# A change to a kernel

A Trainium2 kernel in Tile for eight cores. Each change is traced through the code before it is run; then its result is given, and at the end why.

## The inputs

From the reference program:

~~~python
kernel_name = 'mk_adaln_d2_jaxref_r4_4a64d1'
~~~

The reference program's inputs, by name, type and shape, before any split over the cores:

~~~text
L0_attn_x: bfloat16 [4, 2048, 256]
L0_attn_W_qk: bfloat16 [512, 256]
L0_attn_b_qk: bfloat16 [512]
L0_attn_lepe_w: bfloat16 [256, 1, 3]
L0_attn_lepe_b: bfloat16 [256]
L0_ffn_Win: bfloat16 [256, 64]
L0_ffn_bin_: bfloat16 [64]
L0_ffn_W1: bfloat16 [64, 16]
L0_ffn_b1: bfloat16 [64, 16]
L0_ffn_W2: bfloat16 [64, 16]
L0_ffn_b2: bfloat16 [64]
L0_ffn_Wout: bfloat16 [64, 256]
L0_ffn_bout: bfloat16 [256]
L0_c: bfloat16 [4, 256]
L0_wmod: bfloat16 [256, 1536]
L1_attn_Wq: bfloat16 [256, 256]
L1_attn_Wk: bfloat16 [256, 256]
L1_attn_Wv: bfloat16 [256, 256]
L1_attn_Wp: bfloat16 [256, 256]
L1_attn_bp: bfloat16 [256]
L1_ffn_w_gate: bfloat16 [704, 256]
L1_ffn_w_up: bfloat16 [704, 256]
L1_ffn_w_down: bfloat16 [256, 704]
L1_c: bfloat16 [4, 256]
L1_wmod: bfloat16 [256, 1536]
~~~

## The kernel

This version passes the check below.

~~~python
import concourse.bass as bass
import concourse.tile as tile
from concourse import mybir
from concourse.libnrt import (
    PhysicalAddress,
    get_dma_mask_from_physical,
    logical_to_physical_core_id,
)
from concourse.kernels.custom_comms.operand import DstId, remote_transfer
dt = mybir.dt
AF = mybir.ActivationFunctionType
ALU = mybir.AluOpType
AX = mybir.AxisListType
F32, F32R, BF16, F16, I32 = dt.float32, dt.float32r, dt.bfloat16, dt.float16, dt.int32
NODE = 128
CHIP = [list(range(8))]
SHIFT = 70.0
TWO22 = 1.5 * 4194304.0
def input_shard_spec():
    b = ("core_a", "core_b")
    return {
        "L0_attn_x": (b, "hbm", None),
        "L0_c": (b, None),
        "L1_c": (b, None),
    }
def phys_ids(slot):
    return [logical_to_physical_core_id(lg, slot, trn_type="TRN2") for lg in range(NODE)]
def peer_of(arm, rank_of):
    phys = phys_ids(arm.node_id_4 & 1)
    me_l = phys.index(arm.pa.phys)
    me_r = me_l % 8
    to_r = rank_of(me_r)
    pd = phys[me_l - me_r + to_r]
    mask = get_dma_mask_from_physical(arm.pa.phys, pd)
    pa = PhysicalAddress.from_phys(pd)
    return me_r, DstId(rid=pa.rid, pnc=pa.pnc), mask
def p2p(tc, name, src, dst_of, rank_of, acquire, n_from, nsend=16):
    same = phys_ids(0) == phys_ids(1)
    with tc.collective(replica_groups=CHIP, shared_outs=[acquire], sems=1, stream=name) as cc:
        for arm in tc.SwitchCoreId([mybir.EngineType.Pool], n=NODE if same else 4 * NODE):
            me, to, mask = peer_of(arm, rank_of)
            eng = [e for e in range(16) if mask >> e & 1][:nsend]
            assert len(eng) == nsend, (me, mask)
            cc.remote_dma_fused([
                remote_transfer(
                    dst_ids=[to], dma_engine_mask=sum(1 << e for e in eng),
                    remote_sem=cc.sems[0].sem, src=src, dst=dst_of(me),
                )
            ])
            if n_from(me):
                cc.wait_inc(cc.sems[0], n_from(me) * nsend, acquire=[acquire])
def kernel(tc, ins, outs):
    nc = tc.nc
    V, S, G, T = nc.vector, nc.scalar, nc.gpsimd, nc.tensor
    out = outs[0]
    xin = ins["L0_attn_x"]
    PSUM = bass.MemoryType.PSUM
    NT = 8
    cp_cm = tc.tile_pool(name="const", bufs=1)
    cp = cp_cm.__enter__()
    l0_cm = tc.tile_pool(name="l0", bufs=1)
    l0 = l0_cm.__enter__()
    xb = cp.tile([128, NT, 256], BF16, name="xb")
    for i in range(4):
        nc.sync.dma_start(out=xb[:, 2 * i:2 * i + 2, :], in_=xin[0, 256 * i:256 * (i + 1), :].rearrange("(t p) c -> p t c", p=128))
    wqk0 = l0.tile([128, 4, 256], BF16, name="wqk0")
    nc.scalar.dma_start(out=wqk0[:], in_=ins["L0_attn_W_qk"][:, :].rearrange("(t p) c -> p t c", p=128))
    c2 = l0.tile([2, 2, 128], BF16, name="c2")
    nc.scalar.dma_start(out=c2[0:2, 0, :], in_=ins["L0_c"][0, :].rearrange("(k p) -> k p", p=128))
    nc.scalar.dma_start(out=c2[0:2, 1, :], in_=ins["L1_c"][0, :].rearrange("(k p) -> k p", p=128))
    wm = []
    for l in range(2):
        w = l0.tile([128, 2, 1536], BF16, name=f"wm{l}", tag="wm")
        nc.gpsimd.dma_start(out=w[:], in_=ins[f"L{l}_wmod"][:, :].rearrange("(k p) c -> p k c", p=128))
        wm.append(w)
    wl1 = {}
    for n in ("q", "k", "v", "p"):
        w = l0.tile([128, 2, 256], BF16, name=f"w{n}")
        nc.scalar.dma_start(out=w[:], in_=ins[f"L1_attn_W{n}"][:, :].rearrange("(t p) c -> p t c", p=128))
        wl1[n] = w
    win = l0.tile([128, 2, 64], BF16, name="win")
    nc.scalar.dma_start(out=win[:], in_=ins["L0_ffn_Win"][:, :].rearrange("(k p) m -> p k m", p=128))
    rows = l0.tile([10, 128], BF16, name="rows")
    nc.scalar.dma_start(out=rows[0:4, :], in_=ins["L0_attn_b_qk"][:].rearrange("(k p) -> k p", p=128))
    nc.scalar.dma_start(out=rows[4:6, :], in_=ins["L0_attn_lepe_b"][:].rearrange("(k p) -> k p", p=128))
    nc.scalar.dma_start(out=rows[6:8, :], in_=ins["L0_ffn_bout"][:].rearrange("(k p) -> k p", p=128))
    nc.scalar.dma_start(out=rows[8:10, :], in_=ins["L1_attn_bp"][:].rearrange("(k p) -> k p", p=128))
    lw = l0.tile([128, 2, 3], BF16, name="lw")
    nc.sync.dma_start(out=lw[:], in_=ins["L0_attn_lepe_w"][:, 0, :].rearrange("(k p) t -> p k t", p=128))
    r24 = l0.tile([24, 128], BF16, name="r24")
    for i, n in enumerate(("W1", "b1", "W2")):
        nc.sync.dma_start(out=r24[8 * i:8 * i + 8, :], in_=ins[f"L0_ffn_{n}"][:, :].rearrange("(j m) h -> j (m h)", m=8))
    w1d = l0.tile([128, 16], BF16, name="w1d")
    nc.sync.dma_start(out=w1d[0:64, :], in_=ins["L0_ffn_W1"][:, :])
    nc.sync.dma_start(out=w1d[64:128, :], in_=ins["L0_ffn_W1"][:, :])
    bin2 = l0.tile([128, 1], BF16, name="bin2")
    nc.sync.dma_start(out=bin2[0:64, :], in_=ins["L0_ffn_bin_"][:].rearrange("(p o) -> p o", o=1))
    nc.sync.dma_start(out=bin2[64:128, :], in_=ins["L0_ffn_bin_"][:].rearrange("(p o) -> p o", o=1))
    woutp = l0.tile([128, 256], BF16, name="woutp")
    b2p = l0.tile([128, 1], BF16, name="b2p")
    V.memset(woutp[:], 0.0)
    V.memset(b2p[:], 0.0)
    for c in range(4):
        nc.sync.dma_start(out=woutp[32 * c:32 * c + 16, :], in_=ins["L0_ffn_Wout"][16 * c:16 * c + 16, :])
        nc.sync.dma_start(out=b2p[32 * c:32 * c + 16, :], in_=ins["L0_ffn_b2"][16 * c:16 * c + 16].rearrange("(p o) -> p o", o=1))
    wgu = []
    for n in ("gate", "up"):
        w = cp.tile([128, 6, 256], BF16, name=f"w{n}")
        V.memset(w[:, 5, :], 0.0)
        nc.gpsimd.dma_start(out=w[:, 0:5, :], in_=ins[f"L1_ffn_w_{n}"][0:640, :].rearrange("(t p) c -> p t c", p=128))
        nc.gpsimd.dma_start(out=w[0:64, 5, :], in_=ins[f"L1_ffn_w_{n}"][640:704, :])
        wgu.append(w)
    wdn = cp.tile([128, 2, 704], BF16, name="wdn")
    nc.gpsimd.dma_start(out=wdn[:], in_=ins["L1_ffn_w_down"][:, :].rearrange("(t p) c -> p t c", p=128))
    idf = cp.tile([128, 128], F32, name="idf")
    V.memset(idf[:], 1.0)
    G.affine_select(out=idf[:], in_=idf[:], pattern=[[-1, 128]], compare_op=ALU.is_equal, fill=0.0, base=0, channel_multiplier=1)
    idb = cp.tile([128, 128], BF16, name="idb")
    V.tensor_copy(out=idb[:], in_=idf[:])
    mask8 = cp.tile([128, 8], F32, name="mask8")
    V.memset(mask8[:], 1.0)
    G.affine_select(out=mask8[:], in_=mask8[:], pattern=[[-16, 8]], compare_op=ALU.is_ge, fill=0.0, base=0, channel_multiplier=1)
    G.affine_select(out=mask8[:], in_=mask8[:], pattern=[[16, 8]], compare_op=ALU.is_ge, fill=0.0, base=15, channel_multiplier=-1)
    ones = cp.tile([128, 128], F32, name="ones")
    V.memset(ones[:], 1.0)
    sel = cp.tile([128, 4, 32], F32, name="sel")
    V.memset(sel[:], 1.0)
    G.affine_select(out=sel[:], in_=sel[:], pattern=[[-32, 4], [0, 32]], compare_op=ALU.is_equal, fill=0.0, base=-16, channel_multiplier=1)
    nlo = cp.tile([128, 1], F32, name="nlo")
    V.memset(nlo[:], -1.0)
    G.affine_select(out=nlo[:], in_=nlo[:], pattern=[[0, 1]], compare_op=ALU.is_ge, fill=0.0, base=-64, channel_multiplier=1)
    nshift = cp.tile([128, 1], F32, name="nshift")
    V.memset(nshift[:], -SHIFT)
    par = cp.tile([128, 8, 2], F32, name="par")
    V.memset(par[:], 0.0)
    for i in range(8):
        V.memset(par[:, i, 1 - i % 2:2 - i % 2], 1.0)
    fl = cp.tile([128, 2], F32, name="fl")
    pid = nc.vector.partition_id()
    V.tensor_copy(out=fl[:], in_=par[:, bass.ds(pid, 1), :].rearrange("p a b -> p (a b)"))
    def rsqrt(out_ap, var_ap, pool, n):
        v = pool.tile([128, n], F32, name="rs_v")
        y = pool.tile([128, n], F32, name="rs_y")
        t = pool.tile([128, n], F32, name="rs_t")
        V.tensor_scalar(out=v[:], in0=var_ap, scalar1=1e-5, scalar2=None, op0=ALU.add)
        V.tensor_scalar(out=y[:].bitcast(I32), in0=v[:].bitcast(I32), scalar1=1, scalar2=None, op0=ALU.logical_shift_right)
        V.tensor_scalar(out=y[:].bitcast(I32), in0=y[:].bitcast(I32), scalar1=-1.0, scalar2=float(0x5F3759DF), op0=ALU.mult, op1=ALU.add)
        for it in range(3):
            V.tensor_tensor(out=t[:], in0=y[:], in1=y[:], op=ALU.mult)
            V.tensor_tensor(out=t[:], in0=t[:], in1=v[:], op=ALU.mult)
            V.tensor_scalar(out=t[:], in0=t[:], scalar1=-0.5, scalar2=1.5, op0=ALU.mult, op1=ALU.add)
            V.tensor_tensor(out=out_ap if it == 2 else y[:], in0=y[:], in1=t[:], op=ALU.mult)
    def ln_params(views, pool, P=128):
        n = len(views)
        st = pool.tile([128, n, 6], F32, name="ln_st")
        mv = pool.tile([128, n, 2], F32, name="ln_mv")
        r = pool.tile([128, n], F32, name="ln_r")
        m = pool.tile([128, n], F32, name="ln_m")
        for i, x_ in enumerate(views):
            V.bn_stats(out=st[:, i, :], in_=x_)
            V.bn_aggr(out=mv[:, i, :], in_=st[:, i, :])
        rsqrt(r[:], mv[:, :, 1], pool, n)
        V.scalar_tensor_tensor(out=m[:], in0=mv[:, :, 0], scalar=-1.0, in1=r[:], op0=ALU.mult, op1=ALU.mult)
        return r, m
    def quant(pool, x_, o_, nb, post, tiny=False):
        n = nb * 16
        xv = x_.rearrange("p (b k) -> p b k", k=16)
        am = pool.tile([128, nb], F32, name=f"q_am{nb}")
        V.tensor_reduce(out=am[:], in_=xv, axis=AX.X, op=ALU.max, apply_absolute_value=True)
        V.tensor_scalar(out=am[:], in0=am[:], scalar1=1.0 / 6.0, scalar2=1e-12, op0=ALU.mult, op1=ALU.max)
        inv = pool.tile([128, nb], F32, name=f"q_inv{nb}")
        V.reciprocal(out=inv[:], in_=am[:])
        xn = pool.tile([128, n], F32, name=f"q_xn{nb}", tag="q_xn")
        V.tensor_scalar(out=inv[:], in0=inv[:], scalar1=1.0 - 2.0 ** -23, scalar2=None, op0=ALU.mult)
        V.tensor_tensor(out=xn[:].rearrange("p (b k) -> p b k", k=16), in0=xv, in1=inv[:].unsqueeze(2).to_broadcast([128, nb, 16]), op=ALU.mult)
        mg = pool.tile([128, n], F32, name=f"q_mg{nb}", tag="q_mg")
        V.tensor_scalar(out=mg[:].bitcast(I32), in0=xn[:].bitcast(I32), scalar1=0x7F800000, scalar2=None, op0=ALU.bitwise_and)
        V.tensor_scalar(out=mg[:], in0=mg[:], scalar1=1.0, scalar2=TWO22, op0=ALU.max, op1=ALU.mult)
        V.tensor_tensor(out=xn[:], in0=xn[:], in1=mg[:], op=ALU.add)
        V.tensor_tensor(out=xn[:], in0=xn[:], in1=mg[:], op=ALU.subtract)
        if post != 1.0:
            V.tensor_scalar(out=am[:], in0=am[:], scalar1=post, scalar2=None, op0=ALU.mult)
        V.tensor_tensor(out=o_.rearrange("p (b k) -> p b k", k=16), in0=xn[:].rearrange("p (b k) -> p b k", k=16), in1=am[:].unsqueeze(2).to_broadcast([128, nb, 16]), op=ALU.mult)
    def signclamp(pool, ap, n):
        a = pool.tile([128, n], F32, name=f"sc{n}")
        V.tensor_scalar(out=a[:], in0=ap, scalar1=-1.0, scalar2=None, op0=ALU.mult)
        V.tensor_tensor(out=a[:], in0=a[:], in1=ap, op=ALU.max)
        V.tensor_scalar(out=a[:], in0=a[:], scalar1=0.25, scalar2=None, op0=ALU.max)
        s = pool.tile([128, n], F32, name=f"ss{n}")
        V.tensor_scalar(out=s[:], in0=ap, scalar1=0.0, scalar2=2.0, op0=ALU.is_ge, op1=ALU.mult)
        V.scalar_tensor_tensor(out=ap, in0=s[:], scalar=-1.0, in1=a[:], op0=ALU.add, op1=ALU.mult)
    xres = cp.tile([128, NT, 256], F32, name="xres")
    KT = cp.tile([128, 4, 2048], F16, name="KT")
    VT = cp.tile([128, 16, 16, 17], F32, name="VT")
    G.memset(VT[:, :, :, 16:17], 1.0)
    modB = [cp.tile([128, 6, 256], F32, name=f"modB{l}") for l in range(2)]
    WqP = l0.tile([128, 2, 16, 2, 16], BF16, name="WqP")
    WkP = l0.tile([128, 2, 16, 2, 16], BF16, name="WkP")
    WvT = l0.tile([128, 2, 256], BF16, name="WvT")
    WpT = cp.tile([128, 4, 256], F32, name="WpT")
    QA = cp.tile([128, 4, 1024], F16, name="QA")
    QB = cp.tile([128, 4, 1024], F16, name="QB")
    nlor = cp.tile([128, 1], F32, name="nlor")
    V.tensor_reduce(out=nlor[:], in_=idf[:].rearrange("p (r u d) -> p r u d", u=2, d=16)[:, :, 1, :], axis=AX.XY, op=ALU.add, negate=True)
    w2_cm = tc.tile_pool(name="wk", bufs=2)
    wk = w2_cm.__enter__()
    ps_cm = tc.tile_pool(name="ps", bufs=2, space=PSUM)
    ps = ps_cm.__enter__()
    modC = []
    for l in range(2):
        pc = ps.tile([128, 512], F32, name="pA")
        pcb = pc[:].bitcast(BF16)
        T.transpose(pcb[:, 0:2], c2[0:2, l, :], idb[0:2, 0:2])
        sc = wk.tile([128, 2], F32, name="sc")
        V.tensor_copy(out=sc[:], in_=pcb[:, 0:2])
        th = wk.tile([128, 2], F32, name="th")
        S.activation(th[:], sc[:], AF.Tanh, scale=0.5)
        V.tensor_scalar(out=th[:], in0=th[:], scalar1=1.0, scalar2=0.5, op0=ALU.add, op1=ALU.mult)
        V.tensor_tensor(out=sc[:], in0=sc[:], in1=th[:], op=ALU.mult)
        hl = wk.tile([128, 2, 2], BF16, name="hl")
        V.tensor_copy(out=hl[:, 0, :], in_=sc[:])
        V.tensor_tensor(out=hl[:, 1, :], in0=sc[:], in1=hl[:, 0, :], op=ALU.subtract)
        rep = wk.tile([128, 2, 2, 128], BF16, name="rep")
        V.tensor_copy(out=rep[:], in_=hl[:].unsqueeze(3).to_broadcast([128, 2, 2, 128]))
        for j in range(3):
            pm = ps.tile([128, 512], F32, name="pA")
            n = 0
            for k in range(2):
                for h in range(2):
                    T.matmul(pm[:], rep[:, h, k, :], wm[l][:, k, 512 * j:512 * j + 512], start=(n == 0), stop=(n == 3))
                    n += 1
            S.copy(out=modB[l][:, 2 * j:2 * j + 2, :].rearrange("p a b -> p (a b)"), in_=pm[:])
        for i in (2, 5):
            signclamp(wk, modB[l][:, i, :], 256)
        for i in (1, 4):
            V.tensor_scalar(out=modB[l][:, i, :], in0=modB[l][:, i, :], scalar1=1.0, scalar2=None, op0=ALU.add)
        mc = cp.tile([128, 6, 2], F32, name=f"modC{l}")
        pm = ps.tile([128, 512], F32, name="pA")
        for i in range(6):
            for k in range(2):
                T.transpose(pm[:, 2 * i + k:2 * i + k + 1], modB[l][0:1, i, 128 * k:128 * k + 128], idf[0:1, 0:1])
        V.tensor_copy(out=mc[:].rearrange("p a b -> p (a b)"), in_=pm[:, 0:12])
        modC.append(mc)
    SA, CA, GA, SB, CB, GB = range(6)
    def wtrans(dst_fn, src, nt, eng=None):
        for t in range(nt):
            for k in range(2):
                pw = ps.tile([128, 512], F32, name="pA")
                pwb = pw[:].bitcast(BF16)
                T.transpose(pwb[:, 0:128], src[:, t, 128 * k:128 * k + 128], idb[:])
                dst_fn(k, t, pwb[:, 0:128])
    WqkT = l0.tile([128, 2, 512], F32, name="WqkT")
    wtrans(lambda k, t, p: V.tensor_copy(out=WqkT[:, k, 128 * t:128 * t + 128], in_=p), wqk0, 4)
    pr = ps.tile([128, 512], F32, name="pA")
    prb = pr[:].bitcast(BF16)
    T.transpose(prb[:, 0:10], rows[:], idb[0:10, 0:10])
    T.transpose(prb[:, 16:40], r24[:], idb[0:24, 0:24])
    colC = cp.tile([128, 40], F32, name="colC")
    V.tensor_copy(out=colC[:, 0:10], in_=prb[:, 0:10])
    V.tensor_copy(out=colC[:, 16:40], in_=prb[:, 16:40])
    bkB = l0.tile([128, 256], F32, name="bkB")
    lbB = l0.tile([128, 256], F32, name="lbB")
    boB = l0.tile([128, 256], F32, name="boB")
    bpB = l0.tile([128, 256], F32, name="bpB")
    def rowbcast(dst, i0):
        pb = ps.tile([128, 512], F32, name="pA")
        for k in range(2):
            dg = wk.tile([128, 128], F32, name="dg")
            V.tensor_scalar(out=dg[:], in0=idf[:], scalar1=colC[:, i0 + k:i0 + k + 1], scalar2=None, op0=ALU.mult)
            T.matmul(pb[:, 128 * k:128 * k + 128], ones[:], dg[:], start=True, stop=True)
        V.tensor_copy(out=dst[:], in_=pb[:, 0:256])
    rowbcast(bkB, 2)
    rowbcast(lbB, 4)
    rowbcast(boB, 6)
    rowbcast(bpB, 8)
    V.tensor_tensor(out=lbB[:], in0=lbB[:], in1=modB[0][:, GA, :], op=ALU.mult)
    V.tensor_tensor(out=boB[:], in0=boB[:], in1=modB[0][:, GB, :], op=ALU.mult)
    V.tensor_tensor(out=bpB[:], in0=bpB[:], in1=modB[1][:, GA, :], op=ALU.mult)
    lwf = l0.tile([128, 2, 3], F32, name="lwf")
    V.tensor_tensor(out=lwf[:], in0=lw[:], in1=modC[0][:, GA, :].unsqueeze(2).to_broadcast([128, 2, 3]), op=ALU.mult)
    cdg = l0.tile([128, 2, 3, 128], F32, name="cdg")
    for k in range(2):
        for t in range(3):
            V.tensor_scalar(out=cdg[:, k, t, :], in0=idf[:], scalar1=lwf[:, k, t:t + 1], scalar2=None, op0=ALU.mult)
    winD = l0.tile([128, 2, 2, 64], F32, name="winD")
    V.tensor_copy(out=winD[:], in_=win[:].unsqueeze(2).to_broadcast([128, 2, 2, 64]))
    m64 = wk.tile([128, 64], F32, name="m64")
    V.tensor_tensor(out=m64[:], in0=idf[:, 0:64], in1=idf[:, 64:128], op=ALU.add)
    Wex = l0.tile([128, 64, 16], F32R, name="Wex")
    V.tensor_tensor(out=Wex[:], in0=m64[:].unsqueeze(2).to_broadcast([128, 64, 16]), in1=w1d[:].unsqueeze(1).to_broadcast([128, 64, 16]), op=ALU.mult)
    Wct = l0.tile([128, 8, 32], F32, name="Wct")
    V.memset(Wct[:], 0.0)
    for j in range(8):
        o = 8 * (j % 2)
        V.tensor_scalar(out=Wct[:, j, o:o + 8], in0=mask8[:], scalar1=colC[:, 32 + j:33 + j], scalar2=None, op0=ALU.mult)
    binf = l0.tile([128, 1], F32, name="binf")
    V.tensor_copy(out=binf[:], in_=bin2[:])
    b2f = l0.tile([128, 1], F32, name="b2f")
    V.tensor_copy(out=b2f[:], in_=b2p[:])
    WoG = l0.tile([128, 256], F32, name="WoG")
    V.tensor_tensor(out=WoG[:], in0=woutp[:], in1=modB[0][:, GB, :], op=ALU.mult)
    def dup(w):
        def f(k, t, p):
            V.tensor_copy(out=w[:, k, 8 * t:8 * t + 8, :, :], in_=p.rearrange("p (r d) -> p r d", d=16).unsqueeze(2).to_broadcast([128, 8, 2, 16]))
        return f
    wtrans(dup(WqP), wl1["q"], 2)
    wtrans(dup(WkP), wl1["k"], 2)
    wtrans(lambda k, t, p: V.tensor_copy(out=WvT[:, k, 128 * t:128 * t + 128], in_=p), wl1["v"], 2)
    wpp = l0.tile([128, 2, 16, 32], BF16, name="wpp")
    V.memset(wpp[:], 0.0)
    for t in range(2):
        V.tensor_copy(out=wpp[:, t, :, 0:16], in_=wl1["p"][:, t, :].rearrange("p (r d) -> p r d", d=16))
    for t in range(2):
        for g in range(4):
            pw = ps.tile([128, 512], F32, name="pA")
            pwb = pw[:].bitcast(BF16)
            T.transpose(pwb[:, 0:128], wpp[:, t, 4 * g:4 * g + 4, :].rearrange("p a b -> p (a b)"), idb[:])
            V.tensor_tensor(out=WpT[:, g, 128 * t:128 * t + 128], in0=pwb[:, 0:128], in1=modB[1][:, GA, 128 * t:128 * t + 128], op=ALU.mult)
    hT = l0.tile([128, 2, 1026], F32, name="hT")
    xnr = l0.tile([128, NT, 2, 130], F32, name="xnr")
    V.memset(xnr[:, :, :, 128:130], 1.0)
    r0, m0 = ln_params([xb[:, t, :] for t in range(NT)], wk)
    for t in range(NT):
        V.tensor_scalar(out=xnr[:, t, :, 0:128], in0=xb[:, t, :].rearrange("p (k c) -> p k c", k=2), scalar1=r0[:, t:t + 1], scalar2=m0[:, t:t + 1], op0=ALU.mult, op1=ALU.add)
    def to_chan(dst, src_of, t4, mc, sh, sc_, off):
        for k in range(2):
            pt = ps.tile([128, 512], F32, name="pA")
            for j in range(4):
                T.transpose(pt[:, 128 * j:128 * j + 128], src_of(4 * t4 + j, k), idf[:])
            S.activation(dst[:, k, off + 512 * t4:off + 512 * t4 + 512], pt[:], AF.Identity, scale=mc[:, sc_, k:k + 1], bias=mc[:, sh, k:k + 1])
    for t4 in range(2):
        to_chan(hT, lambda t, k: xnr[:, t, k, 0:128], t4, modC[0], SA, CA, 1)
    kv_ps = [ps.tile([128, 512], F32, name=f"pkv{k}", bufs=1) for k in range(2)]
    for t in range(NT):
        pk = ps.tile([128, 512], F32, name="pA")
        for k in range(2):
            T.matmul(pk[:, 0:256], hT[:, k, 1 + 128 * t:129 + 128 * t], WqkT[:, k, 256:512], start=(k == 0), stop=(k == 1))
        y = wk.tile([128, 256], F32, name="ky")
        V.tensor_tensor(out=y[:], in0=pk[:, 0:256], in1=bkB[:], op=ALU.add)
        e = wk.tile([128, 256], F32, name="ke")
        em = wk.tile([128, 256], F32, name="kem")
        V.tensor_scalar(out=em[:], in0=y[:], scalar1=0.0, scalar2=None, op0=ALU.min)
        S.activation(e[:], em[:], AF.Exp)
        kf = wk.tile([128, 256], F32, name="kf")
        V.scalar_tensor_tensor(out=kf[:], in0=y[:], scalar=0.0, in1=e[:], op0=ALU.max, op1=ALU.add)
        for k in range(2):
            T.matmul(kv_ps[k][:, 0:130], kf[:, 128 * k:128 * k + 128], xnr[:, t, k, :], start=(t == 0), stop=(t == NT - 1))
    snd = l0.tile([128, 2, 132], F32, name="snd")
    for k in range(2):
        V.tensor_copy(out=snd[:, k, 0:130], in_=kv_ps[k][:, 0:130])
        V.tensor_copy(out=snd[:, k, 130:131], in_=hT[:, k, 1024:1025])
        V.tensor_copy(out=snd[:, k, 131:132], in_=hT[:, k, 1:2])
    rcv = cp.tile([128, 2, 132], F32, name="rcv")
    V.memset(rcv[:], 0.0)
    p2p(tc, "kv", snd[:].rearrange("p a b -> p (a b)"), lambda me: rcv[:].rearrange("p a b -> p (a b)"), lambda r: r ^ 1, rcv[:].rearrange("p a b -> p (a b)"), lambda me: 1)
    qT = l0.tile([128, 2, 1024], F32, name="qT")
    for t4 in range(2):
        for m in range(2):
            pq = ps.tile([128, 512], F32, name="pA")
            for k in range(2):
                T.matmul(pq[:], WqkT[:, k, 128 * m:128 * m + 128], hT[:, k, 1 + 512 * t4:513 + 512 * t4], start=(k == 0), stop=(k == 1))
            em = wk.tile([128, 512], F32, name="qem", bufs=1)
            V.tensor_scalar(out=em[:], in0=pq[:], scalar1=colC[:, m:m + 1], scalar2=0.0, op0=ALU.add, op1=ALU.min)
            e = wk.tile([128, 512], F32, name="qe", bufs=1)
            S.activation(e[:], em[:], AF.Exp)
            r = wk.tile([128, 512], F32, name="qr", bufs=1)
            V.tensor_scalar(out=r[:], in0=pq[:], scalar1=colC[:, m:m + 1], scalar2=0.0, op0=ALU.add, op1=ALU.max)
            V.tensor_tensor(out=qT[:, m, 512 * t4:512 * t4 + 512], in0=r[:], in1=e[:], op=ALU.add)
    kvs = l0.tile([128, 2, 130], F32, name="kvs")
    V.tensor_tensor(out=kvs[:], in0=snd[:, :, 0:130], in1=rcv[:, :, 0:130], op=ALU.add)
    for k in range(2):
        V.tensor_scalar(out=hT[:, k, 0:1], in0=rcv[:, k, 130:131], scalar1=fl[:, 0:1], scalar2=None, op0=ALU.mult)
        V.tensor_scalar(out=hT[:, k, 1025:1026], in0=rcv[:, k, 131:132], scalar1=fl[:, 1:2], scalar2=None, op0=ALU.mult)
    kvb = l0.tile([128, 2, 128], F32, name="kvb")
    ksb = l0.tile([128, 2, 8], F32, name="ksb")
    for k in range(2):
        cs = slice(128 * k, 128 * k + 128)
        u = wk.tile([128, 128], F32, name="kvu")
        V.tensor_tensor(out=u[:], in0=kvs[:, k, 0:128], in1=modB[0][:, CA, cs], op=ALU.mult)
        u2 = wk.tile([128, 128], F32, name="kvu2")
        V.scalar_tensor_tensor(out=u2[:], in0=modB[0][:, SA, cs], scalar=kvs[:, k, 128:129], in1=u[:], op0=ALU.mult, op1=ALU.add)
        V.scalar_tensor_tensor(out=u[:], in0=u2[:], scalar=1.0 / 2048.0, in1=modB[0][:, GA, cs], op0=ALU.mult, op1=ALU.mult)
        V.tensor_tensor(out=kvb[:, k, :].rearrange("p (a b) -> p a b", b=16), in0=u[:].rearrange("p (a b) -> p a b", b=16), in1=mask8[:].unsqueeze(2).to_broadcast([128, 8, 16]), op=ALU.mult)
        V.tensor_scalar(out=ksb[:, k, :], in0=mask8[:], scalar1=kvs[:, k, 128:129], scalar2=1.0 / 2048.0, op0=ALU.mult, op1=ALU.mult)
    dn_ps = ps.tile([128, NT, 16], F32, name="pdn", bufs=1)
    zz = l0.tile([128, NT, 16], F32, name="zz")
    for t in range(NT):
        for k in range(2):
            T.matmul(dn_ps[:, t, 8 * k:8 * k + 8], qT[:, k, 128 * t:128 * t + 128], ksb[:, k, :], start=True, stop=True, skip_group_check=True)
    zf = zz[:].rearrange("p a b -> p (a b)")
    V.tensor_scalar(out=zf, in0=dn_ps[:].rearrange("p a b -> p (a b)"), scalar1=1e-6, scalar2=None, op0=ALU.add)
    zr = l0.tile([128, NT, 16], F32, name="zr")
    V.reciprocal(out=zr[:].rearrange("p a b -> p (a b)"), in_=zf)
    for t in range(NT):
        pn = ps.tile([128, 512], F32, name="pA")
        pe = ps.tile([128, 512], F32, name="pB")
        for k in range(2):
            ks = slice(128 * k, 128 * k + 128)
            T.matmul(pn[:, ks], qT[:, k, 128 * t:128 * t + 128], kvb[:, k, :], start=True, stop=True, skip_group_check=True)
            for s in range(3):
                T.matmul(pe[:, ks], hT[:, k, 128 * t + s:128 * t + s + 128], cdg[:, k, s, :], start=(s == 0), stop=(s == 2), skip_group_check=True)
        u = wk.tile([128, 256], F32, name="au")
        V.tensor_tensor(out=u[:].rearrange("p (h d) -> p h d", d=16), in0=pn[:, 0:256].rearrange("p (h d) -> p h d", d=16), in1=zr[:, t, :].unsqueeze(2).to_broadcast([128, 16, 16]), op=ALU.mult)
        V.tensor_tensor(out=u[:], in0=u[:], in1=pe[:, 0:256], op=ALU.add)
        u2 = wk.tile([128, 256], F32, name="au2")
        G.tensor_tensor(out=u2[:], in0=xb[:, t, :], in1=lbB[:], op=ALU.add)
        V.tensor_tensor(out=xres[:, t, :], in0=u[:], in1=u2[:], op=ALU.add)
    def norm_tiles(dstt, views, pool):
        r, m = ln_params(views, pool)
        for i, x_ in enumerate(views):
            V.tensor_scalar(out=dstt[:, i, 0:256], in0=x_, scalar1=r[:, i:i + 1], scalar2=m[:, i:i + 1], op0=ALU.mult, op1=ALU.add)
    fT = l0.tile([128, 2, 1024], F32, name="fT", tag="xnr")
    for t4 in range(2):
        xn = wk.tile([128, 4, 256], F32, name="xn4", bufs=1)
        norm_tiles(xn, [xres[:, 4 * t4 + j, :] for j in range(4)], wk)
        to_chan(fT, lambda t, k, xn=xn: xn[:, t % 4, 128 * k:128 * k + 128], t4, modC[0], SB, CB, 0)
        p_s = ps.tile([128, 512], F32, name="pA")
        for k in range(2):
            T.matmul(p_s[:], winD[:, k, :, :].rearrange("p a b -> p (a b)"), fT[:, k, 512 * t4:512 * t4 + 512], start=(k == 0), stop=(k == 1))
        s2 = wk.tile([128, 512], F32, name="s2", bufs=1)
        V.tensor_scalar(out=s2[:], in0=p_s[:], scalar1=binf[:, 0:1], scalar2=None, op0=ALU.add)
        shi = wk.tile([128, 512], F32R, name="shi", bufs=1)
        V.tensor_copy(out=shi[:], in_=s2[:])
        shl = wk.tile([128, 512], F32R, name="shl", bufs=1)
        V.scalar_tensor_tensor(out=shl[:], in0=shi[:].bitcast(F32), scalar=nlo[:, 0:1], in1=s2[:], op0=ALU.mult, op1=ALU.add)
        pg = ps.tile([128, 512], F32, name="pg", bufs=1)
        hid = []
        for j in range(8):
            px = ps.tile([128, 512], F32, name="pB")
            T.matmul(px[:], Wex[:, 8 * j:8 * j + 8, :].rearrange("p a b -> p (a b)"), shl[:], start=True, stop=True)
            hd = wk.tile([128, 512], F32, name="hid", bufs=3)
            if j % 2 == 0:
                S.activation(hd[:], px[:], AF.Relu, bias=colC[:, 24 + j:25 + j])
            else:
                V.tensor_scalar(out=hd[:], in0=px[:], scalar1=colC[:, 24 + j:25 + j], scalar2=0.0, op0=ALU.add, op1=ALU.max)
            c = j // 2
            T.matmul(pg[32 * c:32 * c + 32, :], Wct[:, j, :], hd[:], start=(j % 2 == 0), stop=(j % 2 == 1), tile_position=(0, 32 * c), skip_group_check=True)
        gs = wk.tile([128, 512], F32, name="gs", bufs=1)
        V.tensor_scalar(out=gs[:], in0=pg[:], scalar1=b2f[:, 0:1], scalar2=None, op0=ALU.add)
        for j in range(4):
            t = 4 * t4 + j
            po = ps.tile([128, 512], F32, name="pA")
            T.matmul(po[:, 0:256], gs[:, 128 * j:128 * j + 128], WoG[:], start=True, stop=True)
            G.tensor_tensor(out=xres[:, t, :], in0=xres[:, t, :], in1=boB[:], op=ALU.add)
            V.tensor_tensor(out=xres[:, t, :], in0=xres[:, t, :], in1=po[:, 0:256], op=ALU.add)
    h1 = l0.tile([128, 2, 2, 2, 512], F16, name="h1", tag="hT")
    h1o = l0.tile([128, 2, 2, 2, 512], F16, name="h1o", tag="qT")
    G.memset(h1o[:].rearrange("p a b c d -> p (a b c d)"), 0.0)
    def flat(ap):
        return ap.rearrange("p a b c -> p (a b c)")
    def hilo_cols(dst, t4, src_of):
        for k in range(2):
            pt = ps.tile([128, 512], F32, name="pA")
            for j in range(4):
                T.transpose(pt[:, 128 * j:128 * j + 128], src_of(4 * t4 + j, k), idf[:])
            sc_, sh = modC[1][:, CA, k:k + 1], modC[1][:, SA, k:k + 1]
            hf = wk.tile([128, 512], F32, name="hf", tag="qe", bufs=1)
            S.activation(hf[:], pt[:], AF.Identity, scale=sc_, bias=sh)
            S.activation(dst[:, t4, 0, k, :], pt[:], AF.Identity, scale=sc_, bias=sh)
            V.tensor_tensor(out=dst[:, t4, 1, k, :], in0=hf[:], in1=dst[:, t4, 0, k, :], op=ALU.subtract)
    def mm4(o, lhs_of, rhs_of):
        n = 0
        for e in range(2):
            for k in range(2):
                T.matmul(o, lhs_of(e, k), rhs_of(e, k), start=(n == 0), stop=(n == 3))
                n += 1
    def projq(t4):
        cs = slice(512 * t4, 512 * t4 + 512)
        for g in range(4):
            pq = ps.tile([128, 512], F32, name="pA")
            mm4(pq[:], lambda e, k: WqP[:, k, 4 * g:4 * g + 4, :, :].rearrange("p a b c -> p (a b c)"), lambda e, k: h1[:, t4, e, k, :])
            S.copy(out=QA[:, g, cs], in_=pq[:])
            V.tensor_tensor(out=QB[:, g, cs], in0=pq[:], in1=QA[:, g, cs], op=ALU.subtract)
    def projk(src, t4, off):
        cs = slice(off + 512 * t4, off + 512 * t4 + 512)
        for g in range(4):
            pq = ps.tile([128, 512], F32, name="pA")
            mm4(pq[:], lambda e, k: WkP[:, k, 4 * g:4 * g + 4, :, :].rearrange("p a b c -> p (a b c)"), lambda e, k: src[:, t4, e, k, :])
            khi = wk.tile([128, 512], F16, name="khi", tag="ke")
            (S.copy if g % 2 else V.tensor_copy)(out=khi[:], in_=pq[:])
            V.scalar_tensor_tensor(out=KT[:, g, cs], in0=khi[:], scalar=nlor[:, 0:1], in1=pq[:], op0=ALU.mult, op1=ALU.add)
    def projv(src, t, off):
        pv_ = ps.tile([128, 512], F32, name="pB")
        ts = slice(128 * (t % 4), 128 * (t % 4) + 128)
        mm4(pv_[:, 0:256], lambda e, k: src[:, t // 4, e, k, ts], lambda e, k: WvT[:, k, :])
        V.tensor_copy(out=VT[:, off + t, :, 0:16], in_=pv_[:, 0:256].rearrange("p (h d) -> p h d", d=16))
    for t4 in range(2):
        xn = wk.tile([128, 4, 256], F32, name="xn4", bufs=1)
        norm_tiles(xn, [xres[:, 4 * t4 + j, :] for j in range(4)], wk)
        hilo_cols(h1, t4, lambda t, k, xn=xn: xn[:, t % 4, 128 * k:128 * k + 128])
    p2p(tc, "h1", h1[:].rearrange("p a b c d -> p (a b c d)"), lambda me: h1o[:].rearrange("p a b c d -> p (a b c d)"), lambda r: r ^ 1, h1o[:].rearrange("p a b c d -> p (a b c d)"), lambda me: 1)
    for t in range(NT):
        G.tensor_tensor(out=xres[:, t, :], in0=xres[:, t, :], in1=bpB[:], op=ALU.add)
    for t4 in range(2):
        projq(t4)
        projk(h1, t4, 0)
    for t in range(NT):
        projv(h1, t, 0)
    for t4 in range(2):
        projk(h1o, t4, 1024)
    for t in range(NT):
        projv(h1o, t, 8)
    ps_cm.__exit__(None, None, None)
    w2_cm.__exit__(None, None, None)
    l0_cm.__exit__(None, None, None)
    CHUNKS = [(256 * i, 256) for i in range(4)]
    NQ = 256
    gp_cm = tc.tile_pool(name="gp", bufs=1)
    gp = gp_cm.__enter__()
    wgT = [gp.tile([128, 2, 704], F32R, name=f"wgT{i}") for i in range(2)]
    wdT = gp.tile([128, 6, 256], BF16, name="wdT")
    gath, oall = [], []
    for c, (q0, nq) in enumerate(CHUNKS):
        gt = gp.tile([128, 8, nq // 128, 256], BF16, name=f"gath{c}")
        G.memset(gt[:], 0.0)
        gath.append(gt)
        oall.append(gp.tile([128, nq // 128, 256], BF16, name=f"oall{c}"))
    w3_cm = tc.tile_pool(name="w3", bufs=1)
    w3 = w3_cm.__enter__()
    def quant_weights(pM):
        for i in range(2):
            for t in range(0, 6, 2):
                q = w3.tile([128, 704], F32, name="wq")
                xf = w3.tile([128, 704], F32, name="th", bufs=2)
                G.tensor_copy(out=xf[:, 0:512], in_=wgu[i][:, t:t + 2, :].rearrange("p a b -> p (a b)"))
                quant(w3, xf[:, 0:512], q[:, 0:512], 32, 1.0)
                yield 2 if t or i else 4
                pw = pM.tile([128, 512], F32, name="pm")
                n = 256 if t < 4 else 192
                for k in range(2):
                    for u in range(2):
                        m = 128 if t + u < 5 else 64
                        T.transpose(pw[:, 256 * k + 128 * u:256 * k + 128 * u + m], q[0:m, 256 * u + 128 * k:256 * u + 128 * k + 128], idf[0:m, 0:m])
                V.tensor_copy(out=wgT[i][:, :, 128 * t:128 * t + n], in_=pw[:].rearrange("p (k c) -> p k c", k=2)[:, :, 0:n])
                yield 1
        for t in range(2):
            q = w3.tile([128, 704], F32, name="wq")
            xf = w3.tile([128, 704], F32, name="th", bufs=2)
            G.tensor_copy(out=xf[:], in_=wdn[:, t, :])
            quant(w3, xf[:], q[:], 44, 1.0)
            yield 3
            for j0 in range(0, 6, 3):
                pw = pM.tile([128, 512], F32, name="pm")
                for j in range(j0, j0 + 3):
                    n = 128 if j < 5 else 64
                    T.transpose(pw[0:n, 128 * (j - j0):128 * (j - j0) + 128], q[:, 128 * j:128 * j + n], idf[:])
                for j in range(j0, j0 + 3):
                    n = 128 if j < 5 else 64
                    V.tensor_tensor(out=wdT[0:n, j, 128 * t:128 * t + 128], in0=pw[0:n, 128 * (j - j0):128 * (j - j0) + 128], in1=modB[1][0:n, GB, 128 * t:128 * t + 128], op=ALU.mult)
                yield 2
    def outproj(c, j, pM):
        t = CHUNKS[c][0] // 128 + j
        po = pM.tile([128, 512], F32, name="pm")
        for g in range(4):
            T.matmul(po[:, 0:256], oT[c % 2][:, g, 128 * j:128 * j + 128], WpT[:, g, :], start=(g == 0), stop=(g == 3))
        V.tensor_tensor(out=xres[:, t, :], in0=xres[:, t, :], in1=po[:, 0:256], op=ALU.add)
    def ffn_norm(c, aff):
        t0 = CHUNKS[c][0] // 128
        r, m = ln_params([xres[:, t0 + j, :] for j in range(2)], w3)
        xqs = []
        for j in range(2):
            hb = w3.tile([128, 256], F32, name="hb", bufs=2)
            V.tensor_scalar(out=hb[:], in0=xres[:, t0 + j, :], scalar1=r[:, j:j + 1], scalar2=m[:, j:j + 1], op0=ALU.mult, op1=ALU.add)
            aff.tensor_tensor(out=hb[:], in0=hb[:], in1=modB[1][:, CB, :], op=ALU.mult)
            aff.tensor_tensor(out=hb[:], in0=hb[:], in1=modB[1][:, SB, :], op=ALU.add)
            xq = w3.tile([128, 256], F32, name="xq", bufs=2)
            quant(w3, hb[:], xq[:], 16, 1.0)
            xqs.append(xq)
        return xqs
    def ffn_xt(xq, pM, evac):
        xqT = w3.tile([128, 2, 128], F32R, name="xqT", bufs=2)
        pt = pM.tile([128, 512], F32, name="pm")
        for k in range(2):
            T.transpose(pt[:, 128 * k:128 * k + 128], xq[:, 128 * k:128 * k + 128], idf[:])
        evac(out=xqT[:].rearrange("p a b -> p (a b)"), in_=pt[:, 0:256])
        return xqT
    def ffn_gu(xqT, th, cs, pM):
        w = cs.stop - cs.start
        pg = pM.tile([128, 512], F32, name="pm")
        for i in range(2):
            for k in range(2):
                T.matmul(pg[:, 256 * i:256 * i + w], xqT[:, k, :], wgT[i][:, k, cs], start=(k == 0), stop=(k == 1), skip_group_check=True)
        S.activation(th[:, cs], pg[:, 0:w], AF.Tanh, scale=0.5)
        V.scalar_tensor_tensor(out=th[:, cs], in0=th[:, cs], scalar=1.0, in1=pg[:, 0:w], op0=ALU.add, op1=ALU.mult)
        V.scalar_tensor_tensor(out=th[:, cs], in0=th[:, cs], scalar=0.5, in1=pg[:, 256:256 + w], op0=ALU.mult, op1=ALU.mult)
    def ffn_ht(hq, pM, evac):
        pb = pM.tile([128, 512], F32, name="pm")
        pbb = pb[:].bitcast(BF16)
        hqT = w3.tile([128, 6, 128], BF16, name="hqT", bufs=2)
        for k in range(6):
            n = 128 if k < 5 else 64
            T.transpose(pbb[0:n, 128 * k:128 * k + 128], hq[:, 128 * k:128 * k + n], idb[:])
        evac(out=hqT[:, 0:5, :].rearrange("p a b -> p (a b)"), in_=pbb[:, 0:640])
        evac(out=hqT[0:64, 5, :], in_=pbb[0:64, 640:768])
        return hqT
    def ffn_down(c, j, hqT, pM):
        pd = pM.tile([128, 512], F32, name="pm")
        for k in range(6):
            n = 128 if k < 5 else 64
            T.matmul(pd[:, 0:256], hqT[0:n, k, :], wdT[0:n, k, :], start=(k == 0), stop=(k == 5))
        V.tensor_tensor(out=oall[c][:, j, :], in0=xres[:, CHUNKS[c][0] // 128 + j, :], in1=pd[:, 0:256], op=ALU.add)
    GU = [slice(0, 256), slice(256, 512), slice(512, 704)]
    def new_th():
        return w3.tile([128, 704], F32, name="th", bufs=2)
    def quant_h(th):
        hq = w3.tile([128, 704], BF16, name="hq", bufs=2)
        quant(w3, th[:], hq[:], 44, 1.0)
        return hq
    def ffn(c, pM, evac, aff):
        for j in range(2):
            outproj(c, j, pM)
            yield 1
        xqs = ffn_norm(c, aff)
        yield 4
        tA = ffn_xt(xqs[0], pM, evac)
        yield 1
        thA = new_th()
        for i in range(2):
            ffn_gu(tA, thA, GU[i], pM)
            yield 2
        tB = ffn_xt(xqs[1], pM, evac)
        yield 1
        ffn_gu(tA, thA, GU[2], pM)
        yield 2
        hA = quant_h(thA)
        thB = new_th()
        for i in range(3):
            ffn_gu(tB, thB, GU[i], pM)
            yield 2
        hB = quant_h(thB)
        hTA = ffn_ht(hA, pM, evac)
        yield 1
        ffn_down(c, 0, hTA, pM)
        yield 3
        hTB = ffn_ht(hB, pM, evac)
        yield 1
        ffn_down(c, 1, hTB, pM)
        yield 1
    def gather(c):
        q0, nq = CHUNKS[c]
        gt = gath[c]
        p2p(tc, f"out{c}", oall[c][:].rearrange("p a b -> p (a b)"), lambda me: gt[:, me, :, :].rearrange("p a b -> p (a b)"), lambda r: 0,
            gt[:].rearrange("p r a b -> p (r a b)"), lambda me: 8 if me == 0 else 0, nsend=2)
        ov = out[:, :, :].rearrange("b (h t p) c -> p b h t c", h=2, p=128)
        t0, nt = q0 // 128, nq // 128
        for r in range(8):
            nc.sync.dma_start(out=ov[:, r // 2, r % 2, t0:t0 + nt, :], in_=gt[:, r, :, :])
    oT = [w3.tile([128, 4, NQ], F32, name=f"oT{i}") for i in range(2)]
    EPE, EACT = mybir.EngineType.PE, mybir.EngineType.Activation
    with tc.tile_pool(name="pS", bufs=3, space=PSUM) as pS, tc.tile_pool(name="pV", bufs=1, space=PSUM) as pV, \
            tc.tile_pool(name="pM", bufs=1, space=PSUM) as pM, tc.tile_pool(name="eb", bufs=6) as eb, \
            tc.manual_schedule(engines={EPE, EACT}):
        PVt = pV.tile([128, 512], F32, name="PVt")
        V.memset(PVt[:], 0.0)
        def scores(c, g, kp):
            qs = slice(CHUNKS[c][0], CHUNKS[c][0] + NQ)
            Ss = [pS.tile([128, 1024], F32, name="Sp") for _ in range(2)]
            for i in range(2):
                kt = 2 * kp + i
                for qq in range(2):
                    for h in range(4):
                        o = 512 * (h % 2) + NQ * i
                        T.matmul(Ss[h // 2][:, o:o + NQ], KT[32 * h:32 * h + 32, g, 128 * kt:128 * kt + 128], (QA, QB)[qq][32 * h:32 * h + 32, g, qs], start=(qq == 0), stop=(qq == 1), tile_position=(32 * h, 0), skip_group_check=True)
            Es = []
            for f in range(2):
                E = eb.tile([128, 1024], F32, name="E")
                S.activation(E[:], Ss[f][:], AF.Exp, scale=0.25, bias=nshift[:, 0:1])
                Es.append(E)
            return Es
        def pv(c, g, kp, Es):
            for i in range(2):
                kt = 2 * kp + i
                for h in range(4):
                    o = 512 * (h % 2) + NQ * i
                    T.matmul(PVt[32 * h:32 * h + 17, 0:NQ], VT[:, kt, 4 * g + h, :], Es[h // 2][:, o:o + NQ], start=(kt == 0), stop=(kt == 15), tile_position=(0, 32 * h), skip_group_check=True)
        def fin(c, g):
            osb = w3.tile([128, NQ], F32, name="osb", bufs=2)
            V.tensor_copy(out=osb[:], in_=PVt[:, 0:NQ])
            rc = w3.tile([128, NQ], F32, name="rc", bufs=2)
            V.tensor_scalar(out=rc[:], in0=osb[:], scalar1=1e-36, scalar2=None, op0=ALU.max)
            V.reciprocal(out=rc[:], in_=rc[:])
            yield 3
            Db = pM.tile([128, 512], F32, name="pm")
            T.matmul(Db[:, 0:NQ], sel[:].rearrange("p a b -> p (a b)"), rc[:], start=True, stop=True)
            V.tensor_tensor(out=oT[c % 2][:, g, :], in0=osb[:], in1=Db[:, 0:NQ], op=ALU.mult)
        jobs = []
        def step():
            for job in list(jobs):
                job[1] -= 1
                if job[1] <= 0:
                    nxt = next(job[0], None)
                    if nxt is None:
                        jobs.remove(job)
                    else:
                        job[1] = nxt
        prev = None
        jobs.append([quant_weights(pM), 0])
        for c in range(4):
            for g in range(4):
                for kp in range(8):
                    step()
                    Es = scores(c, g, kp)
                    if prev is not None:
                        pv(*prev)
                        if prev[2] == 7:
                            jobs.append([fin(prev[0], prev[1]), 0])
                            if prev[1] == 3:
                                jobs.append([ffn(prev[0], pM, V.tensor_copy, G), 5])
                    prev = (c, g, kp, Es)
            if c > 0:
                while len(jobs) > 0:
                    step()
                gather(c - 1)
        pv(*prev)
        for _ in fin(3, 3):
            pass
    with tc.tile_pool(name="pT", bufs=6, space=PSUM) as pT:
        for _ in ffn(3, pT, S.copy, V):
            pass
    gather(3)
    w3_cm.__exit__(None, None, None)
    gp_cm.__exit__(None, None, None)
    cp_cm.__exit__(None, None, None)
~~~

## The check

Each version is built for the chip and then run in the instruction-level simulator with its race detector on. The run must end, and the outputs must be finite and agree with the reference within bounds. A version can fail by a data race, a semaphore race, a deadlock, NaN or inf, wrong values, a read of memory that it has not written, or a refusal by the build. The simulator fills memory that was never written with NaN and refuses most reads of bytes that still belong to an earlier tile. Tile gives a tile its slot at its first write; tiles of one tag take their slots in the order in which the code first writes them, while other ready work may be reordered; a deadlock over slots is found when the kernel is built.

## Change 1, to the kernel above

~~~diff
--- before.py
+++ after.py
@@ -606,7 +606,70 @@
         hq = w3.tile([128, 704], BF16, name="hq", bufs=2)
         quant(w3, th[:], hq[:], 44, 1.0)
         return hq
+    def exact_rows(c, pS, pM, eb):
+        qlo = CHUNKS[c][0]
+        for t in range(2):
+            ot = w3.tile([128, 4, 4, 32], F32, name="otok")
+            V.memset(ot[:].rearrange("p a b c -> p (a b c)"), 0.0)
+            qs = slice(qlo + 128 * t, qlo + 128 * t + 128)
+            with tc.For_i(0, 4) as g:
+                kg = eb.tile([128, 1024], F32, name="E")
+                kg16 = kg[:].bitcast(F16)
+                V.tensor_copy(out=kg16, in_=KT[:, bass.ds(g, 1), :].rearrange("p a b -> p (a b)"))
+                qg = w3.tile([128, 2, 128], F16, name="qg")
+                for qq in range(2):
+                    V.tensor_copy(out=qg[:, qq, :], in_=(QA, QB)[qq][:, bass.ds(g, 1), qs].rearrange("p a b -> p (a b)"))
+                for r in range(4):
+                    rs = slice(32 * r, 32 * r + 32)
+                    Ss = [pS.tile([128, 1024], F32, name="Sp") for _ in range(2)]
+                    for kb in range(4):
+                        for qq in range(2):
+                            T.matmul(Ss[kb // 2][:, 512 * (kb % 2):512 * (kb % 2) + 512], qg[rs, qq, :], kg16[rs, 512 * kb:512 * kb + 512], start=(qq == 0), stop=(qq == 1), tile_position=(32 * r, 0), skip_group_check=True)
+                    mx = w3.tile([128, 4], F32, name="fmx")
+                    for f in range(2):
+                        V.tensor_reduce(out=mx[:, f:f + 1], in_=Ss[f][:], axis=AX.X, op=ALU.max)
+                    V.tensor_tensor(out=mx[:, 2:3], in0=mx[:, 0:1], in1=mx[:, 1:2], op=ALU.max)
+                    V.tensor_scalar(out=mx[:, 3:4], in0=mx[:, 2:3], scalar1=-0.25, scalar2=None, op0=ALU.mult)
+                    acc = pM.tile([128, 512], F32, name="pm")
+                    Es = []
+                    for f in range(2):
+                        E = eb.tile([128, 1024], F32, name="E")
+                        S.activation(E[:], Ss[f][:], AF.Exp, scale=0.25, bias=mx[:, 3:4])
+                        Es.append(E)
+                    for f in range(2):
+                        tp = pS.tile([128, 1024], F32, name="Sp")
+                        for j in range(8):
+                            T.transpose(tp[:, 128 * j:128 * j + 128], Es[f][:, 128 * j:128 * j + 128], idf[:])
+                        ET = eb.tile([128, 1024], F32, name="E")
+                        V.tensor_copy(out=ET[:], in_=tp[:])
+                        for j in range(8):
+                            kt = 8 * f + j
+                            T.matmul(acc[:, 0:17], ET[:, 128 * j:128 * j + 128], VT[:, kt, bass.ds(4 * g + r, 1), :].rearrange("p a b -> p (a b)"), start=(kt == 0), stop=(kt == 15))
+                    rr = w3.tile([128, 1], F32, name="frr")
+                    V.reciprocal(out=rr[:], in_=acc[:, 16:17])
+                    V.tensor_scalar(out=ot[:, bass.ds(g, 1), r, 0:16].rearrange("p a b -> p (a b)"), in0=acc[:, 0:16], scalar1=rr[:, 0:1], scalar2=None, op0=ALU.mult)
+            for g in range(4):
+                pt = pM.tile([128, 512], F32, name="pm")
+                T.transpose(pt[:, 0:128], ot[:, g, :, :].rearrange("p a b -> p (a b)"), idf[:])
+                V.tensor_copy(out=oT[c % 2][:, g, 128 * t:128 * t + 128], in_=pt[:, 0:128])
+    def guard(c, pM):
+        k = chk[c % 2]
+        bad = w3.tile([128, 3], F32, name="bad")
+        V.tensor_reduce(out=bad[:, 0:1], in_=k[:, 0, :], axis=AX.X, op=ALU.max)
+        V.tensor_reduce(out=bad[:, 1:2], in_=k[:, 1, :], axis=AX.X, op=ALU.min)
+        V.tensor_scalar(out=bad[:, 0:1], in0=bad[:, 0:1], scalar1=1e30, scalar2=None, op0=ALU.is_gt)
+        V.tensor_scalar(out=bad[:, 1:2], in0=bad[:, 1:2], scalar1=1e-35, scalar2=None, op0=ALU.is_lt)
+        V.tensor_tensor(out=bad[:, 2:3], in0=bad[:, 0:1], in1=bad[:, 1:2], op=ALU.add)
+        pf = pM.tile([128, 512], F32, name="pm")
+        T.matmul(pf[0:1, 0:1], bad[:, 2:3], ones[:, 0:1], start=True, stop=True)
+        flag = w3.tile([1, 1], I32, name="flag", bufs=2)
+        V.tensor_copy(out=flag[:], in_=pf[0:1, 0:1])
+        rv = nc.values_load(flag[0:1, 0:1], engines=[mybir.EngineType.PE, mybir.EngineType.Activation, mybir.EngineType.DVE], min_val=0, max_val=256)
+        with tc.If(rv > 0):
+            exact_rows(c, *pools)
     def ffn(c, pM, evac, aff):
+        if c < 3:
+            guard(c, pM)
         for j in range(2):
             outproj(c, j, pM)
             yield 1
@@ -646,10 +709,13 @@
         for r in range(8):
             nc.sync.dma_start(out=ov[:, r // 2, r % 2, t0:t0 + nt, :], in_=gt[:, r, :, :])
     oT = [w3.tile([128, 4, NQ], F32, name=f"oT{i}") for i in range(2)]
+    chk = [w3.tile([128, 2, 4], F32, name=f"chk{i}") for i in range(2)]
+    pools = []
     EPE, EACT = mybir.EngineType.PE, mybir.EngineType.Activation
     with tc.tile_pool(name="pS", bufs=3, space=PSUM) as pS, tc.tile_pool(name="pV", bufs=1, space=PSUM) as pV, \
             tc.tile_pool(name="pM", bufs=1, space=PSUM) as pM, tc.tile_pool(name="eb", bufs=6) as eb, \
             tc.manual_schedule(engines={EPE, EACT}):
+        pools.extend([pS, pM, eb])
         PVt = pV.tile([128, 512], F32, name="PVt")
         V.memset(PVt[:], 0.0)
         def scores(c, g, kp):
@@ -683,6 +749,8 @@
             Db = pM.tile([128, 512], F32, name="pm")
             T.matmul(Db[:, 0:NQ], sel[:].rearrange("p a b -> p (a b)"), rc[:], start=True, stop=True)
             V.tensor_tensor(out=oT[c % 2][:, g, :], in0=osb[:], in1=Db[:, 0:NQ], op=ALU.mult)
+            V.tensor_reduce(out=chk[c % 2][:, 0, g:g + 1], in_=Db[:, 0:NQ], axis=AX.X, op=ALU.max)
+            V.tensor_reduce(out=chk[c % 2][:, 1, g:g + 1], in_=Db[:, 0:NQ], axis=AX.X, op=ALU.min)
         jobs = []
         def step():
             for job in list(jobs):
@@ -714,6 +782,7 @@
         pv(*prev)
         for _ in fin(3, 3):
             pass
+        guard(3, pM)
     with tc.tile_pool(name="pT", bufs=6, space=PSUM) as pT:
         for _ in ffn(3, pT, S.copy, V):
             pass
~~~

### Trace

1. Hunks in order.
- `exact_rows`: new w3 tags `otok`, `qg`, `fmx`, `frr`; uses pS `Sp`, pM `pm`, eb `E`; reads KT, QA, QB, VT with runtime indices; rewrites `oT[c % 2]`.
- `guard`: new w3 tags `bad`, `flag`; one `pm` tile; a register load on PE, Activation and DVE; an `If`.
- `ffn`: calls `guard(c, pM)` for c < 3.
- `chk`, `pools`: two [128, 2, 4] F32 tiles and a list filled with pS, pM, eb.
- `fin`: two reductions of `Db` into `chk`.
- Tail: `guard(3, pM)` after `fin(3, 3)`.

2. Space, per partition.
- const: xb 4096, wgate and wup 6144, wdn 2816, idf 512, idb 256, ones 512, sel 512, xres 8192, KT 16384, VT 17408, modB 12288, WpT 4096, QA and QB 16384, rcv 1056, and the small tiles about 400. That is 91,056.
- gp: wgT 11264, wdT 3072, gath 32768, oall 4096. That is 51,200.
- w3 before: wq 2816, th 5632, the am and inv tiles 736, q_xn and q_mg 5632, hb, xq and xqT 6144, hqT 3072, hq 2816, norm tiles about 200, oT 8192, osb and rc 4096. That is 39,336.
- eb: 6 x 4096 = 24,576.
- Sum before: 206,168. Added: otok 2048, qg 512, and chk, bad, flag, fmx and frr about 224 with 32-byte padding. Sum after: 208,952.

The Trainium skill puts usable SBUF at about 208 KiB (212,992 bytes). About 4,000 bytes remain, more than rounding of the small tiles can consume. PSUM pools are unchanged: 3 x 2 + 1 + 1 = 8 banks.

3. Does `guard` see all four columns of `chk`? After pv(c,3,7), `fin(c,3)` is appended with 0 and `ffn` with 5. Step 1: fin goes to -1, runs and yields 3; ffn becomes 4. Steps 2 and 3: fin 2, 1; ffn 3, 2. Step 4: fin reaches 0, writes Db, oT and both chk columns for g = 3; ffn becomes 1. Step 5: ffn reaches 0 and runs `guard`. Columns 0..2 come from jobs that finish well before. For c = 3, `for _ in fin(3, 3): pass` precedes `guard(3, pM)`, and the earlier jobs are drained by `while len(jobs) > 0`. chk[0] is rewritten by c = 2 long after guard(0) is emitted. Every byte read is written first.

4. Values in the guard. `sel` is one at p = 32a + 16, so Db row m holds rc of the denominator row of its head. Rows 17..31 of PVt are zero by memset, giving rc about 1e36, times zero, which is finite. `is_gt` 1e30 fires for a denominator below 1e-30, and `is_lt` 1e-35 for one above 1e35. With 2048 keys around logit 0 the denominator is about 2048 * e^-70 = 8e-28, so rc is about 1e27 and the flag stays 0. It would take every logit of a row sitting well below zero, or one near 150. The ordinary path already passes on these inputs, so the branch is probably not taken. The sum is at most 256, matching `max_val=256`.

5. Operand rules in the guard. The matmul has M = 1, N = 1, K = 128 in F32 and writes PSUM; the copy out of PSUM is on Vector. The reductions read Db on Vector, one PSUM input each. `flag` is an SBUF I32 tile. These are legal.

6. `pm` has one slot. Could another job hold it when `guard` runs? quant_weights, fin and the ffn helpers each write and evacuate `pm` between two yields. `pf` dies at the `flag` copy, before `acc`. Each `acc` dies after the Vector scale, then the next r takes the slot. No cycle arises.

7. `E` slots, six. At guard time `prev` still holds two E tiles whose `pv` comes after the `If`. The older pairs were read by `pv` already emitted. Inside: kg takes one (3 live), Es two (5), ET for f = 0 one (6). ET for f = 1 needs a slot, and Es[0] is free after its eight transposes, which precede it on PE. At r = 1, Es[1] and both ET tiles are finished, so two are free again. At r = 3 the count is the same. Slots come from a free pool, so kg and prev staying live do not block.

8. `Sp` slots, three. Ss takes two and tp for f = 0 the third; tp for f = 1 takes an Ss slot that Exp has released. For the next r, Ss waits on Exp and the ET copy, both already emitted. Row tiles 32r and 32(r+1) meet in a bank only after that release, so different row tiles do not write one bank together.

9. Arithmetic if taken. `qg[rs, qq, :]` is [32, 128] F16 and `kg16[rs, ...]` is [32, 512] F16; the bitcast of 1024 F32 gives 2048 F16, equal to a KT row. Each output fills one 2 KiB bank with its own start, so no open group is cleared. Ss[f] covers keys 1024f onward; block j is kt = 8f + j, matching VT's tile. Acc column 16 is the sum because VT column 16 is ones. `otok` is zeroed, heads land at 32r..32r+15, and the transpose gives oT rows that match WpT's padding. The max is subtracted, so the sum is at least 1. The values agree with the ordinary path.

10. Runtime-index operands: `QA[:, bass.ds(g, 1), qs]` and `ot[:, bass.ds(g, 1), r, 0:16]` merge a size-1 dim whose step is not contiguous. `par[:, bass.ds(pid, 1), :]` in the passing code is contiguous, so it does not settle this. A dim of count 1 has no second element to misplace, so the merged pattern is well defined; whether the rearrange accepts it is not printed.

11. Control flow. The compute in the `If` body touches only PE, Activation and DVE, exactly the engines of `values_load`; no DMA or collective work sits inside, so cores that branch differently do not miss a peer. `tc.For_i` carries an all-engine barrier at its back edge, while the condition is loaded on three engines. How the builder maps the idle engines is not printed. A builder check could object before any run. PE and Activation keep program order, so everything the `If` depends on is ahead of it, and oT's later reader `outproj` follows it.

12. Weighing. No certain fault was found. The remaining doubt lies in the builder's handling of a loop inside a three-engine `If`, and then in the size-1 merges. The riskiest new access is the conditional rewrite of `oT`; the order of `guard(c, pM)` ahead of `outproj(c, j, pM)`, with fin's last write one step earlier, closes it. The forecast is a pass, with a build refusal as the main alternative.

Verdict before the run: it passes the check (chance of passing: 66 in 100).

### Result

The version deadlocked.

~~~text
concourse.bass_interp.DeadlockException: Deadlock detected!
Tile E_5017 (needed by I-5002, BassTileConditionalBlock from kernel.py::668) is waiting for a slot of tag 'E' (without tag= or offset=, a tile's tag is its name) of pool 'eb' (bufs=6); only 2 of that tag's slots are held (by E_4968, E_4970), but this control-flow block can't start until as many are free as its body uses.
If the tiles on a line above must be live at the same time, raise bufs= for their tag or give some of them another tag.
Core 0, ins I-5554, InstMatmult from kernel.py::555 deadlocked waiting for instruction I-5268, InstTensorCopy from kernel.py::654 to complete in instruction I-5554
Core 0, ins I-5554, InstMatmult from kernel.py::555 deadlocked waiting for instruction I-5002, BassTileConditionalBlock from kernel.py::668 to start in instruction I-5554
Core 0, ins I-5554, InstMatmult from kernel.py::555 deadlocked waiting for instruction I-5551, InstMatmult from kernel.py::653 to start in instruction I-5554
Core 0, ins I-5555, InstMatmult from kernel.py::555 deadlocked waiting for instruction I-5271, InstTensorCopy from kernel.py::654 to complete in instruction I-5555
Core 0, ins I-5555, InstMatmult from kernel.py::555 deadlocked waiting for instruction I-5554, InstMatmult from kernel.py::555 to start in instruction I-5555
Core 0, ins I-5555, InstMatmult from kernel.py::555 deadlocked waiting for instruction I-5551, InstMatmult from kernel.py::653 to start in instruction I-5555
Core 0, ins I-5556, InstMatmult from kernel.py::555 deadlocked waiting for instruction I-5555, InstMatmult from kernel.py::555 to start in instruction I-5556
Core 0, ins I-5557, InstMatmult from kernel.py::555 deadlocked waiting for instruction I-5277, In
~~~

## Why change 1 failed

Another version passed the same check. Against the failing version (the hunks that bear on the fault; 2 others are left out):

~~~diff
--- before.py
+++ after.py
@@ -60,7 +60,7 @@
     cp = cp_cm.__enter__()
     l0_cm = tc.tile_pool(name="l0", bufs=1)
     l0 = l0_cm.__enter__()
-    xb = cp.tile([128, NT, 256], BF16, name="xb")
+    xb = l0.tile([128, NT, 256], BF16, name="xb")
     for i in range(4):
         nc.sync.dma_start(out=xb[:, 2 * i:2 * i + 2, :], in_=xin[0, 256 * i:256 * (i + 1), :].rearrange("(t p) c -> p t c", p=128))
     wqk0 = l0.tile([128, 4, 256], BF16, name="wqk0")
@@ -608,20 +608,24 @@
         return hq
     def exact_rows(c, pS, pM, eb):
         qlo = CHUNKS[c][0]
+        Ss = [pS.tile([128, 1024], F32, name="Sp") for _ in range(2)]
+        tp = pS.tile([128, 1024], F32, name="Sp")
+        acc = pM.tile([128, 512], F32, name="pm")
+        E = eb.tile([128, 1024], F32, name="E")
+        ET = eb.tile([128, 1024], F32, name="E")
+        kg = w3.tile([128, 1024], F32, name="kg")
+        kg16 = kg[:].bitcast(F16)
+        qg = w3.tile([128, 2, 128], F16, name="qg")
         for t in range(2):
             ot = w3.tile([128, 4, 4, 32], F32, name="otok")
             V.memset(ot[:].rearrange("p a b c -> p (a b c)"), 0.0)
             qs = slice(qlo + 128 * t, qlo + 128 * t + 128)
             with tc.For_i(0, 4) as g:
-                kg = eb.tile([128, 1024], F32, name="E")
-                kg16 = kg[:].bitcast(F16)
                 V.tensor_copy(out=kg16, in_=KT[:, bass.ds(g, 1), :].rearrange("p a b -> p (a b)"))
-                qg = w3.tile([128, 2, 128], F16, name="qg")
                 for qq in range(2):
                     V.tensor_copy(out=qg[:, qq, :], in_=(QA, QB)[qq][:, bass.ds(g, 1), qs].rearrange("p a b -> p (a b)"))
                 for r in range(4):
                     rs = slice(32 * r, 32 * r + 32)
-                    Ss = [pS.tile([128, 1024], F32, name="Sp") for _ in range(2)]
                     for kb in range(4):
                         for qq in range(2):
                             T.matmul(Ss[kb // 2][:, 512 * (kb % 2):512 * (kb % 2) + 512], qg[rs, qq, :], kg16[rs, 512 * kb:512 * kb + 512], start=(qq == 0), stop=(qq == 1), tile_position=(32 * r, 0), skip_group_check=True)
@@ -630,17 +634,10 @@
                         V.tensor_reduce(out=mx[:, f:f + 1], in_=Ss[f][:], axis=AX.X, op=ALU.max)
                     V.tensor_tensor(out=mx[:, 2:3], in0=mx[:, 0:1], in1=mx[:, 1:2], op=ALU.max)
                     V.tensor_scalar(out=mx[:, 3:4], in0=mx[:, 2:3], scalar1=-0.25, scalar2=None, op0=ALU.mult)
-                    acc = pM.tile([128, 512], F32, name="pm")
-                    Es = []
                     for f in range(2):
-                        E = eb.tile([128, 1024], F32, name="E")
                         S.activation(E[:], Ss[f][:], AF.Exp, scale=0.25, bias=mx[:, 3:4])
-                        Es.append(E)
-                    for f in range(2):
-                        tp = pS.tile([128, 1024], F32, name="Sp")
                         for j in range(8):
-                            T.transpose(tp[:, 128 * j:128 * j + 128], Es[f][:, 128 * j:128 * j + 128], idf[:])
-                        ET = eb.tile([128, 1024], F32, name="E")
+                            T.transpose(tp[:, 128 * j:128 * j + 128], E[:, 128 * j:128 * j + 128], idf[:])
                         V.tensor_copy(out=ET[:], in_=tp[:])
                         for j in range(8):
                             kt = 8 * f + j
~~~

The conditional block `with tc.If(rv > 0):` can never get the `E` slots its body uses. The rule is in the message: a control-flow block "can't start until as many are free as its body uses". The language description agrees, saying an `If` is scheduled as one unit.

`guard` runs inside `step()`, which precedes `scores` and `pv(*prev)` in the loop. By the job counts it runs at the step of kp = 5, so `prev` is the kp = 4 pair. Those two tiles are likely E_4968 and E_4970.

They are released only by `pv(*prev)`. Its matmuls are emitted after the block on PE, whose order is fixed by `tc.manual_schedule(engines={EPE, EACT})`. With 6 slots and 2 held, 4 are free.

The body names `kg`, two `Es` and two `ET` tiles in its first r alone, which makes five. The exact number the block demands is not printed, but it exceeds 4. The block waits for slots that only later PE work frees. The Matmult waits listed after it are followers: the first waits for a TensorCopy of the block.

The repair hoists one `E` and one `ET`, and puts `kg` in `w3`. The body then uses 2, and 2 held plus 2 is within 6. Moving `xb` to `l0` frees the 4096 bytes that `kg` costs. This cures the cycle.

On a chip. The build stops while the instructions are being ordered, so no program exists and nothing reaches a chip.

The trace in hindsight. Step 7 went wrong. It correctly found that `prev` holds two tiles whose `pv` follows the `If`. It then let the body take slots one at a time, with ET for f = 1 reusing the slot of `Es[0]`, and closed with "Slots come from a free pool, so kg and prev staying live do not block". That treats the body as if it were straight-line code.

The assumption left unchecked was that a block may start before all its slots are free. An `If` is scheduled as a discrete unit, so the test was all the slots the body uses, a number that is not printed but exceeds 4, against 4 free slots. By the step's own count the pool was full at 6 with ET for f = 1 still to come. The step also miscounts r = 1: with `Es[1]` and both ET tiles finished, three slots would be free, not two, though the cause does not turn on this.

Step 8 reasons the same way about `Sp`: two `Ss` and two `tp` per r against `bufs=3`. The message names no `Sp` fault; the passing version hoists exactly three. Step 11 is false where it says that, with PE and Activation in program order, "everything the `If` depends on is ahead of it": the slots it needs are freed by `pv(*prev)`, which that same order puts behind it. Step 12 repeated the error by finding no certain fault.

To carry over. When an `If` body takes tiles of a tag of which outside code still holds slots, subtract the held slots from that tag's `bufs` and compare the rest with all the tiles of that tag that the body takes. Then check whether the release of the held ones is emitted after the block on an engine in fixed order.
